# A change to a kernel

A Trainium2 kernel in raw Bass. Each change is traced through the code before it is run; then its result is given, and at the end why.

## The inputs

From the reference program:

~~~python
kernel_name = 'mk_gnn_resnorm_d4_gnn_r64_90af4f'
~~~

The reference program's inputs, by name, type and shape:

~~~text
x: float32 [50000, 128]
src: int32 [25000]
dst: int32 [25000]
edge_attr_128: float32 [25000, 128]
edge_weight: float32 [25000]
L0_gnn_weight: float32 [128, 128]
L0_gnn_bias: float32 [128]
L1_gnn_W: float32 [5, 128, 128]
L1_gnn_b: float32 [5, 128]
L1_gnn_gamma: float32 [5, 128]
L1_gnn_beta: float32 [5, 128]
L2_gnn_W: float32 [128, 128]
L2_gnn_b: float32 [128]
L2_gnn_We: float32 [128, 128]
L2_gnn_be: float32 [128]
L3_gnn_coeffs_t: float32 [3]
L3_gnn_lin_weight: float32 [3, 128, 128]
L3_gnn_lin_bias: float32 [3, 128]
L3_gnn_att_src: float32 [3, 1, 4, 32]
L3_gnn_att_dst: float32 [3, 1, 4, 32]
~~~

## The kernel

This version passes the check below. Parts that the changes do not touch are left out, as marked.

~~~python
import concourse.bass as bass
from concourse import mybir
from contextlib import ExitStack
F32, BF16, I32, U8 = mybir.dt.float32, mybir.dt.bfloat16, mybir.dt.int32, mybir.dt.uint8
ALU, ACT, AX = mybir.AluOpType, mybir.ActivationFunctionType, mybir.AxisListType
P, D = 128, 128
N, E = 50000, 25000
TE = 125
T = E // TE
GR = 4
U = 2 * GR
IT = T // U
TG = T // 2
NG = 5
RG = NG * GR
# ... lines 16 to 24 left out
NJ = 13
CHUNKS = NC_ // NJ
SLOTS = 3
# ... lines 28 to 31 left out
def build(nc, x0, src, dst, ea, ew, w0, b0, w1, b1, gamma, beta, w2, b2, we, be, coef, linw, linb, asrc, adst, out):
    assert CHUNKS % SLOTS == 0 and T * TE == E and IT * U == T and NI * NB * GR == T and NB % NG == 0 and NB % 2 == 0 and CHUNKS * NJ == NC_ and CHUNKS % 2 == 0
    ctx = ExitStack()
    def sb(name, shape, dt=F32):
        return ctx.enter_context(nc.sbuf_tensor(name, shape, dt))
    phase = []
    def sem(name):
        phase.append(nc.alloc_semaphore(name=name))
        return phase[-1]
    def end_phase():
        with nc.Block() as block:
            @block.gpsimd
            def _(pool):
                nc.clear_and_free_semaphores(phase)
        phase.clear()
    def sems(name, n):
        return [sem(f"{name}{i}") for i in range(n)]
    def pool_sems(name, n):
        return [ctx.enter_context(nc.semaphore(f"{name}{i}")) for i in range(n)]
    def dram(name, shape, dt=F32):
        return nc.dram_tensor(name, shape, dt).ap()
# ... lines 53 to 59 stand in the diff
        x1 = dram("x1", (N, D))
        x2n = dram("x2n", (N, D + 1))
        x3 = dram("x3", (N, D))
        xt_d = dram("xt_d", (N, D + 2 * HEADS))
        ad_d = dram("ad_d", (N, HEADS))
        lastpos = dram("lastpos", (N, 1), I32)
        pair_d = dram("pair_d", (T * P, 2))
        hi_d = dram("hi_d", (TG, P), U8)
        tabs = [dram(f"tab{i}", (POS, D)) for i in range(3)]
        big = sb("big", [P, T * (D + HEADS)])
        keyrow = sb("keyrow", [P, TP * P], U8)
        ident = sb("ident", [P, P])
        iota_f = sb("iota_f", [P, NC_ + 1])
        iota_h = sb("iota_h", [P, NC_ + 2], mybir.dt.float16)
        part_i = sb("part_i", [P, 1], I32)
        part_f = sb("part_f", [P, 1])
        ones = sb("ones", [P, P])
        minus_half = sb("minus_half", [P, NC_ + 1])
# ... lines 78 to 87 left out
        WR = sb("WR", [P, NG, GR * P])
# ... lines 89 to 96 left out
        G = sb("G", [P, RG, D + HEADS])
        Y = sb("Y", [P, RG, D])
# ... lines 99 to 102 left out
        UT = sb("UT", [P, GR, P])
        UO = sb("UO", [P, GR, P])
# ... lines 105 to 116 left out
        col = sb("col", [P, 8])
# ... lines 118 to 130 left out
        tt = sb("tt", [P, NJ])
        cf = sb("cf", [P, NG * P + GR * P])
        rows4 = sb("rows4", [4, 2 * D])
        PS = ctx.enter_context(nc.psum_tensor("PS", [P, 8, 4, P], F32))
        CAR, SUM, PA, PB, PC, ACC1, ACC2 = 0, 1, 3, 5, 7, 6, 7
        def bank(b, n=512):
            return PS[:, b, :, :].rearrange("p a b -> p (a b)")[:, 0:n]
        def steady(eng, *values):
            for v in values:
                if not isinstance(v, int):
                    eng.lower_val(v)
            eng.wait_ge(s_go, 1)
# ... lines 143 to 147 left out
        def link(eng, name, ins):
            s, v = chain[name]
            ins.then_inc(s, 1)
            chain[name] = (s, v + 1)
            eng.wait_ge(s, v + 1)
        s_dve, s_go = (ctx.enter_context(nc.semaphore(n)) for n in ("s_dve", "s_go"))
# ... lines 154 to 162 left out
        W3 = [big[0:TG, 4300 + P * k:4300 + P * k + P].bitcast(BF16).rearrange("p (g i) -> p g i", g=2) for k in range(3)]
        KEEP, VA, VB = [tview(k) for k in range(10, 13)]
        FA, FB = (big[0:TG, 5000 + 256 * k:5256 + 256 * k].rearrange("p (g i) -> p g i", g=2) for k in range(2))
# ... lines 166 to 168 left out
        s_ms, s_ld, s_id, s_tr, s_ky, s_tp, s_zf = (sem(n) for n in ("s_ms", "s_ld", "s_id", "s_tr", "s_ky", "s_tp", "s_zf"))
        s_tl, s_cr, s_cf, s_cs = (sem(n) for n in ("s_tl", "s_cr", "s_cf", "s_cs"))
        with nc.Block() as block:
            @block.sync
            def _(sp):
                sp.wait_ge(s_ms, 3)
                n = 0
                for g in range(2):
                    lo = g * TG * TE
                    for t_, v in ((DI, dst), (SI, src), (WF, ew)):
                        sp.dma_start(t_[:, g, 1:TE + 1],
                                     v[lo:lo + TG * TE].rearrange("(t e) -> t e", e=TE)).then_inc(s_ld, 16)
                        n += 1
                prev = dst[0:E].rearrange("(t e) -> t e", e=TE)
                with nc.allow_non_contiguous_dma(reason="one edge of each tile"):
                    sp.dma_start(DI[1:TG, 0, 0:1], prev[0:TG - 1, TE - 1:TE]).then_inc(s_ld, 16)
                    sp.dma_start(DI[:, 1, 0:1], prev[TG - 1:T - 1, TE - 1:TE]).then_inc(s_ld, 16)
                    sp.dma_start(DI[:, 0, TE + 1:TE + 2], prev[1:TG + 1, 0:1]).then_inc(s_ld, 16)
                    sp.dma_start(DI[0:TG - 1, 1, TE + 1:TE + 2], prev[TG + 1:T, 0:1]).then_inc(s_ld, 16)
                sp.wait_ge(s_ky, 1)
                sp.dma_start(keys_d.rearrange("(g t) i -> t g i", g=2), RT).then_inc(s_tp, 16)
                sp.wait_ge(s_tp, 16)
                flat = keys_d.rearrange("t i -> (t i)")
# ... lines 192 to 198 stand in the diff
                sp.wait_ge(s_cs, 96)
            @block.scalar
            def _(act):
                act.wait_ge(s_zf, 1)
                av = agg[0:TAIL0, :].rearrange("(p n) f -> p n f", n=NC_)
                zv = ZB.rearrange("p (n f) -> p n f", f=D)
                for c in range(CHUNKS):
                    act.dma_start(av[:, c * NJ:(c + 1) * NJ, :], zv).then_inc(s_zf, 16)
                act.dma_start(agg[TAIL0:N, :], ZB[0:TAIL, 0:D]).then_inc(s_zf, 16)
                act.wait_ge(s_zf, 1 + 16 * (CHUNKS + 1))
            @block.gpsimd
            def _(pool):
                pool.iota(iota_i, pattern=[[1, NC_ + 1]], base=0, channel_multiplier=0).then_inc(s_id, 1)
                pool.iota(part_i[:], pattern=[[0, 1]], base=0, channel_multiplier=1).then_inc(s_id, 1)
            @block.vector
            def _(dve):
                nc.vector.memset(ZB, 0.0).then_inc(s_zf, 1)
# ... lines 216 to 239 left out
                for g in range(2):
# ... lines 241 to 243 left out
                    nc.vector.tensor_scalar(PUT[:, g, :], DF[:, g, :], float(N), None, ALU.subtract)
# ... lines 245 to 256 left out
                nc.vector.memset(col[:], 0.0).then_inc(s_ky, 1)
                nc.vector.tensor_scalar(KP8[:, :, 2:TE + 2], endrow[:, :, e], -1.0, 1.0, ALU.mult, ALU.add)
                nc.vector.memset(FA, 0.0)
                nc.vector.memset(FB, 0.0)
# ... lines 261 to 264 left out
                for again in range(2):
                    for k, (f, v) in enumerate(((FA, VA), (FB, VB))):
# ... lines 267 to 273 left out
                    nc.vector.tensor_copy(tails[:, 0, :], FA[:, :, TE])
                    nc.vector.tensor_copy(tails[:, 1, :], FB[:, :, TE])
# ... lines 276 to 287 left out
                for k in range(3):
                    link(dve, "dve", nc.vector.tensor_copy(W3[k], VB))
                    if k < 2:
                        link(dve, "dve", nc.vector.tensor_copy(VA, W3[k]))
                        link(dve, "dve", nc.vector.tensor_tensor(VB, VB, VA, ALU.subtract))
# ... lines 293 to 296 left out
                for k, o in enumerate(outs):
# ... lines 298 to 311 left out
            def _(pe):
                pe.wait_ge(s_ky, 2)
                for k, v in enumerate((KT, WF, SF, DGI, PUT, endrow, SEL)):
# ... lines 315 to 317 left out
                for k in range(3):
                    for g in range(2):
                        ins = nc.tensor.matmul(bank(4 + k)[0:1, TG * g:TG * g + TG], tails[:, k, g:g + 1],
# ... lines 321 to 332 left out
        hi, lo = hip[:, :, 0:T], lop[:, :, 0:T]
# ... lines 334 to 341 left out
        s_w = sem("s_w")
        a_idx, a_lr, a_mask, a_row, a_aggT, a_aggC, a_y, a_yc, a_ch, a_hot, a_hist = (
            sem("a_" + n) for n in "idx lr mask row aggT aggC y yc ch hot hist".split())
# ... lines 345 to 366 left out
        def two_stages(eng, one, two, rest=lambda i, h: None):
            one(0, 0)
            rest(0, 0)
            with eng.Fori(0, IT - 1) as i:
# ... lines 371 to 382 left out
        with nc.Block() as block:
# ... lines 384 to 418 left out
            def _(dve):
# ... lines 420 to 423 left out
                link(dve, "dve", nc.vector.tensor_copy(hi, tmp_i))
                link(dve, "dve", nc.vector.scalar_tensor_tensor(lo, hi, -float(NC_), nod, ALU.mult, ALU.add))
                for op, lim, sg in ((ALU.is_lt, 0.0, 1.0), (ALU.is_ge, float(NC_), -1.0)):
                    link(dve, "dve", nc.vector.tensor_scalar(tmp, lo, lim, sg, op, ALU.mult))
                    link(dve, "dve", nc.vector.tensor_tensor(hi, hi, tmp, ALU.subtract))
                    link(dve, "dve", nc.vector.scalar_tensor_tensor(lo, tmp, float(NC_), lo, ALU.mult, ALU.add))
                link(dve, "dve", nc.vector.tensor_scalar(tail_m, nod, float(TAIL0), None, ALU.is_ge))
                link(dve, "dve", nc.vector.tensor_scalar(nod, nod, float(TAIL0), None, ALU.subtract))
                link(dve, "dve", nc.vector.tensor_tensor(nod, nod, hi, ALU.subtract))
                link(dve, "dve", nc.vector.tensor_tensor(nod, nod, tail_m, ALU.mult))
                link(dve, "dve", nc.vector.tensor_tensor(hi, hi, nod, ALU.add))
# ... lines 435 to 440 left out
                link(dve, "dve", nc.vector.tensor_scalar(edge_p[:, 2:3], edge_p[:, 0:1], 1.0, None, ALU.subtract))
                link(dve, "dve", nc.vector.tensor_scalar(hi, hi, edge_p[:, 0:1], edge_p[:, 2:3], ALU.mult, ALU.add))
# ... lines 443 to 481 left out
                nc.vector.tensor_copy(deg[:, 0, :], bank(ACC1, NCOL))
                nc.vector.tensor_copy(deg[:, 1, :], bank(ACC2, NCOL))
# ... lines 484 to 491 left out
            def _(pe):
                accs = [bank(a, NCOL) for a in (ACC1, ACC2)]
# ... lines 494 to 540 left out
        before = big[:, 2400:2400 + P]
        upto = big[:, 2600:2600 + P]
        s_rows, s_pre, s_lp, s_lps, s_ns = (sem(n) for n in ("s_rows", "s_pre", "s_lp", "s_lps", "s_ns"))
        EMPTY = (TE + 1) * T + T - 1
        with nc.Block() as block:
            @block.vector
            def _(dve):
# ... lines 548 to 550 left out
                nc.vector.tensor_reduce(col[:, 0:1], deg[:, 1, 0:NC_], AX.X, ALU.add)
# ... lines 552 to 554 left out
                link(dve, "dve", nc.vector.tensor_copy(col[:, 1:3], PS[:, 0, 0, 0:2]))
                nc.vector.tensor_scalar(qf, iota_f[:, 0:NCOL], 0.0, 1.0, ALU.mult, ALU.add)
                link(dve, "dve", nc.vector.tensor_copy(cum[:, NC_:NCOL], col[:, 2:3]))
                link(dve, "dve", nc.vector.tensor_tensor_scan(cum[:, 0:NC_], qf[:, 0:NC_], deg[:, 1, 0:NC_],
                                                             col[:, 1:2], ALU.mult, ALU.add))
                link(dve, "dve", nc.vector.tensor_scalar(cum, cum, 1.0, None, ALU.subtract))
# ... lines 561 to 565 left out
                link(dve, "dve", nc.vector.tensor_tensor(qf, qf, has, ALU.subtract))
# ... lines 567 to 586 left out
            def _(pe):
                pe.wait_ge(s_rows, 1)
                nc.tensor.matmul(PS[:, 0, 0, 0:1], before, col[:, 0:1], start=True, stop=True)
                nc.tensor.matmul(PS[:, 0, 0, 1:2], upto, deg[:, 1, NC_:NCOL], start=True, stop=False)
                nc.tensor.matmul(PS[:, 0, 0, 1:2], ones[:], col[:, 0:1], start=False, stop=True).then_inc(s_pre, 1)
# ... lines 592 to 612 left out
        def chunks(eng, slots=2):
            with eng.Fori(0, CHUNKS // slots) as i:
# ... lines 615 to 617 left out
        def areas(widths, at=0, slots=2):
            got = []
            for w in widths:
                got.append([big[:, at + s * NJ * w:at + (s + 1) * NJ * w].rearrange("p (n f) -> p n f", f=w)
                            for s in range(slots)])
                at += slots * NJ * w
            return got
        def one_ahead(eng, one, two):
            one(0, 0, 0)
            with eng.Fori(0, CHUNKS // SLOTS - 1) as i:
# ... lines 628 to 637 left out
        def ln_stats(dve, V, c, s, n, st, per=2):
# ... lines 639 to 641 left out
            ins.then_inc(st[s], 1)
            steady(dve, per * n + 1)
            dve.wait_ge(st[s], per * n + 1)
            for j in range(nj):
                ins = nc.vector.bn_aggr(mv[0:np_, s, j, :], st6[0:np_, j, :])
            ins.then_inc(st[s], 1)
        def ln_scale(pool, c, s, n, st, ps, ready):
            np_, nj = size(c)
            steady(pool, 2 * n + 2)
            pool.wait_ge(st[s], 2 * n + 2)
# ... lines 652 to 668 left out
        def ln_inverse(dve, c, s, n, rooted, fix, ready):
# ... lines 670 to 672 left out
            t = tt[0:np_, 0:nj]
# ... lines 674 to 685 left out
        def norm_pass(tag, loads, V, X, xw, into, make_v, extra_x=None, pe_part=None, prelude=None,
                      pool_part=None, after=None):
            ld, vr, rdy, done, stored, st, xtra, used, ps, rooted, fix = (sems(tag + n, SLOTS) for n in (
                "_ld", "_v", "_rdy", "_x", "_st", "_s", "_xt", "_us", "_ps", "_rt", "_fx"))
            pre = sem(tag + "_pre")
            with nc.Block() as block:
                @block.sync
                def _(sp):
                    if prelude:
                        prelude[0](sp, pre)
                    for c, s, n in chunks(sp, SLOTS):
                        np_, nj = size(c)
                        sp.wait_ge(vr[s], n)
                        for buf, t, w in loads:
                            sp.dma_start(buf[s][0:np_, 0:nj, :], chunk(t, c, w)).then_inc(ld[s], 16)
# ... lines 701 to 704 left out
                def _(dve):
                    if prelude:
                        dve.wait_ge(pre, prelude[1])
                    def to_stats(c, s, n):
                        steady(dve, 16 * len(loads) * (n + 1), n)
                        dve.wait_ge(ld[s], 16 * len(loads) * (n + 1))
# ... lines 711 to 713 left out
                        ln_stats(dve, V[s], c, s, n, st, 3 if pool_part else 2)
                    if pool_part:
                        def with_variance(c, s, n):
                            to_stats(c, s, n)
                            np_, nj = size(c)
                            dve.wait_ge(st[s], 3 * n + 2)
                            nc.vector.tensor_scalar(vv[0:np_, s, 0:nj], mv[0:np_, s, 0:nj, 1], EPS, None,
                                                    ALU.add).then_inc(st[s], 1)
# ... lines 722 to 726 left out
                def _(act):
                    def root(c, s, n):
                        np_, nj = size(c)
                        steady(act, 3 * n + 3, n)
                        act.wait_ge(st[s], 3 * n + 3)
# ... lines 732 to 755 left out
                def _(pool):
                    if pool_part:
                        pool_part(pool)
                    else:
                        for c, s, n in chunks(pool, SLOTS):
                            ln_scale(pool, c, s, n, st, ps, rdy)
# ... lines 762 to 764 left out
        m_sum = sem("m_sum")
# ... lines 766 to 786 left out
        g_got, g_cp = ctx.enter_context(nc.semaphore("g_got")), sem("g_cp")
# ... lines 788 to 802 left out
        l_w, l_wr, l_base, l_m, l_rows, l_keep, l_pad, l_first, l_bz, l_bv, l_wp = (
            sem("l_" + n) for n in "w wr base m rows keep pad first bz bv wp".split())
        l_ft, l_sc, l_bk, l_ev, l_dg, l_he, l_mu, l_lr, l_hl, l_hc, l_z, l_za, l_zc, l_xc, l_mk, l_bn, l_bn2, l_st, l_col, l_pw = (
            sem("l_" + n) for n in "ft sc bk ev dg he mu lr hl hc z za zc xc mk bn bn2 st col pw".split())
        l_tab, l_wc = sems("l_tab", NG), sems("l_wc", NG)
        S = [u[:].rearrange("p s f -> p (s f)") for u in UR]
        QR = cf[:, 0:NG * P].rearrange("p (r f) -> p r f", r=NG)
        BD = cf[:, NG * P:NG * P + GR * P]
# ... lines 811 to 822 left out
        def every_group(eng):
            with eng.Fori(0, NI) as i:
                for q in range(NB):
                    yield i, q
        def lagged(eng, one, two):
            one(0, 0)
            with eng.Fori(0, NI - 1) as i:
# ... lines 830 to 838 left out
        def stores_before(l, k, i, q):
            return 2 * NI * (round_of(l, k) + 1) + NB // NG * i + q // NG
        def is_last(i, q):
            return isinstance(i, int) and i == NI - 1 and q == NB - 1
        def weight_row(c):
            return WR[0:3, c, 0:GR * P // 2].bitcast(BF16)
        def l1_loads(sp, i, q):
            n = NB * i + q
            tile = n * GR
            c = q % NG
            sp.dma_start(weight_row(c), w_d[:, bass.ds(tile * P, GR * P)]).then_inc(l_wc[c], 16)
            sp.dma_start(QR[0:GR, c, :], q_d.rearrange("(t f) -> t f", f=P)[bass.ds(tile, GR), :]).then_inc(l_wc[c], 16)
        def l1_stores(sp, l, k):
            if k == 0:
                for q in range(NG):
                    l1_loads(sp, 0, q)
            def stored(i, q, load):
                sp.wait_ge(l_ev, group_no(l, k, i, q) + 3)
                sp.dma_start(rows_of(tab_out(k), (NB * i + q) * GR), group_of(Y, q % NG)).then_inc(l_tab[q % NG], 16)
                if load:
                    l1_loads(sp, i + (q + NG) // NB, (q + NG) % NB)
# ... lines 860 to 862 left out
            for q in range(NB):
                stored(NI - 1, q, k == 0 and q + NG < NB)
        def l1_gather(pool, l, k):
            stored = 16 * 2 * NI * (round_of(l, k) + 1)
            steady(pool, stored)
            for q in range(NG):
                pool.wait_ge(l_tab[q], stored)
            for t in range(T):
                n = t // GR
                if t % U == 0 and n >= NG - 1:
                    free = round_of(l, k) * GPR + n - NG + 4
# ... lines 874 to 879 left out
        flatY, flatG = Y[:].rearrange("p s f -> p (s f)"), G[:].rearrange("p s f -> p (s f)")
# ... lines 881 to 891 left out
        QF, QI, REST, HAS, GF = (flatG[:, T * k:T * k + T] for k in range(5))
        QI = QI.bitcast(I32)
        LOF = flatG[:, 5 * T:6 * T]
        G2 = flatG[:, 8 * T:9 * T].bitcast(I32)
        SELP = [v.rearrange("p (j k n) -> p j k n", j=2, k=2) for v in (
            flatG[:, 0:4 * T], flatG[:, 4 * T:8 * T], flatY[:, 4 * T:8 * T])]
        GS = flatY[:, 0:2 * T].rearrange("p (t k) -> p t k", k=2)
        WV = flatY[:, 2 * T:4 * T].rearrange("p (k t) -> p k t", k=2)
        rowbuf = cf[0:1]
        tile_keep = rowbuf[:, 0:T]
        run = rowbuf[:, T:3 * T + 2].rearrange("p (k t) -> p k t", k=2)
        AB = UT[0:TG].rearrange("p s f -> p (s f)").rearrange("p (g i k) -> p g i k", g=2, k=2)
        SAD = UO[0:TG].rearrange("p s f -> p (s f)").rearrange("p (k g i) -> p k g i", k=2, g=2)
        KPS, KP = (OT[0:TG].rearrange("p s f -> p (s f)")[:, 2 * P * b:2 * P * b + 2 * P]
                   .rearrange("p (g i) -> p g i", g=2) for b in range(2))
        A5 = KPS
        HI8 = HT[0:TG, 1, 0:P // 4].bitcast(U8)
        tail = HT[0:TG, 2, 0:6].rearrange("p (k g) -> p k g", g=2)
        cin1 = HT[0:TG, 2, 8:12].rearrange("p (k g) -> p k g", g=2)
        C3 = big[:, T * P:T * P + 3 * T].rearrange("p (k t) -> p k t", k=3)
        GP = flatG[:, 0:9 * T].rearrange("p (m k t) -> p m k t", m=3, k=3)
        part12 = HT[:, 3, 0:12]
        all12 = HT[:, 3, 16:28]
        rcols = HT[:, 3, 32:36]
        rr = HT[:, 3, 40:49].rearrange("p (m k) -> p m k", m=3)
# ... lines 917 to 928 stand in the diff
            rows_ab = AB.rearrange("p g i k -> p g (i k)")
            sp.dma_start(table, rows_ab).then_inc(o_st, 16)
            sp.wait_ge(o_h8, 1)
# ... lines 932 to 946 stand in the diff
                sp.wait_ge(o_en, g + 1)
                sp.dma_start(rows_of(tabs[2], GR * g), group_of(Y, g % NG)).then_inc(l_tab[g % NG], 16)
                if g + NG < GPR:
                    sp.wait_ge(l_xc, g + 1)
                    coefficient_rows(g + NG)
        def scalars_pool(pool):
            pool.wait_ge(o_idx, 1)
            for r in range(SR):
                pool.wait_ge(o_st, 16 * (r + 1))
                for t in range(TG, T):
                    pool.indirect_dma_start(GS[:, t, :], None, pair_d, bass.IndirectOffsetOnAxis(
                        ap=G2[:, t:t + 1], axis=0)).then_inc(o_got, 16)
        def scalars_dve(dve):
            e = slice(1, TE + 1)
            dve.wait_ge(o_ld, 32)
            for k in range(2):
                ins = nc.vector.tensor_copy(AB[:, :, :, k], SAD[:, k, :, :])
# ... lines 964 to 970 left out
            link(dve, "dve", nc.vector.tensor_tensor(QF, QF, HAS, ALU.subtract))
            link(dve, "dve", nc.vector.tensor_scalar(HAS, REST, float(T), None, ALU.is_ge))
            link(dve, "dve", nc.vector.tensor_tensor(QF, QF, HAS, ALU.add))
            nc.vector.memset(col[:, 7:8], 0.0).then_inc(o_hi, 1)
# ... lines 975 to 988 left out
            link(dve, "dve", nc.vector.tensor_copy(tile_keep, bank(5)[0:1, 0:T]))
# ... lines 990 to 995 left out
            def picked(r, n):
                dve.wait_ge(o_pg, HALF * r + n + 1)
                b = (HALF * r + n) % 3
                if HALF * r + n >= 3:
                    dve.wait_ge(o_rd, HALF * r + n - 2)
# ... lines 1001 to 1003 left out
            def added(r, n):
                dve.wait_ge(o_tt, HALF * r + n + 1)
                nc.vector.tensor_reduce(GS[:, 2 * n:2 * n + 2, :], SELP[(HALF * r + n) % 3], AX.X, ALU.add).then_inc(o_rd, 1)
            for r in range(SR):
# ... lines 1008 to 1012 left out
                for g in range(2):
# ... lines 1014 to 1016 left out
                    else:
                        link(dve, "dve", nc.vector.memset(col[:, 7:8], 0.0))
# ... lines 1019 to 1022 left out
                for k in range(2):
                    for g in range(2):
                        ins = nc.vector.tensor_tensor_scan(AB[:, g, e, k], KPS[:, g, e], PS[0:TG, 4, 2 * k + g, e],
                                                           0.0, ALU.mult, ALU.add)
                link(dve, "dve", ins)
                nc.vector.tensor_copy(tail[:, 0:2, :], AB[:, :, TE, :].rearrange("p g k -> p k g")).then_inc(o_tl, 1)
                dve.wait_ge(o_cr, 2 * r + 2)
                for k in range(2):
                    ins = nc.vector.tensor_tensor_scan(run[:, k, 1:T + 1], tile_keep, bank(5)[0:1, T * k:T * k + T],
                                                       0.0, ALU.mult, ALU.add)
                ins.then_inc(o_tl, 1)
                dve.wait_ge(o_cr, 2 * r + 3)
                link(dve, "dve", nc.vector.tensor_copy(cin1.rearrange("p k g -> p (k g)"), PS[0:TG, 6, 0, 0:4]))
                for k in range(2):
                    for g in range(2):
                        ins = nc.vector.scalar_tensor_tensor(AB[:, g, e, k], KP[:, g, e], cin1[:, k, g:g + 1],
                                                             AB[:, g, e, k], ALU.mult, ALU.add)
                ins.then_inc(o_ab, 1)
                dve.wait_ge(o_ab, r + 2)
                for k in range(2):
                    nc.vector.tensor_tensor(SAD[:, k, :, e], SAD[:, k, :, e], AB[:, :, e, k], ALU.add)
                if r < SR - 1:
# ... lines 1045 to 1050 stand in the diff
                PS[:, 4:6, :, :].rearrange("p b s c -> p (b s) c")[:, 0:6, 0:TG].rearrange("p (k g) c -> p k g c", g=2),
                EC.unsqueeze(1).to_broadcast([P, 3, 2, TG]), ALU.mult))
            for m in range(3):
                ins = nc.vector.tensor_tensor(GP[:, m, :, :], C3[:, m, :].unsqueeze(1).to_broadcast([P, 3, T]), C3,
                                              ALU.mult)
            link(dve, "dve", ins)
            nc.vector.tensor_reduce(part12[:, 0:3], C3, AX.X, ALU.add)
            nc.vector.tensor_reduce(part12[:, 3:12].rearrange("p (m k) -> p m k", m=3), GP, AX.X, ALU.add)
            nc.vector.memset(col[:, 7:8], 0.0).then_inc(o_sm, 1)
            dve.wait_ge(o_rt, 1)
            nc.vector.tensor_copy(all12, PS[:, 4, 0, 0:12])
            link(dve, "dve", nc.vector.tensor_copy(rcols[:, 0:3], PS[:, 4, 1, 0:3]))
            nc.vector.tensor_tensor(r1s, rcols[:, 0:3], all12[:, 0:3], ALU.mult)
            link(dve, "dve", nc.vector.tensor_tensor(rr, rcols[:, 0:3].unsqueeze(2).to_broadcast([P, 3, 3]),
                                                     rcols[:, 0:3].unsqueeze(1).to_broadcast([P, 3, 3]), ALU.mult))
            link(dve, "dve", nc.vector.tensor_tensor(rr, rr, all12[:, 3:12].rearrange("p (m k) -> p m k", m=3),
                                                     ALU.mult))
            for k in range(2):
                nc.vector.tensor_reduce(s12[:, k:k + 1], r1s, AX.X, ALU.add)
                nc.vector.tensor_reduce(s12[:, 2 + k:3 + k], rr.rearrange("p m k -> p (m k)"), AX.X, ALU.add)
            link(dve, "dve", nc.vector.memset(col[:, 7:8], 0.0))
            nc.vector.tensor_scalar(col[:, 0:1], s12[:, 0:1], 1.0 / N, None, ALU.mult)
            nc.vector.tensor_scalar(col[:, 1:2], s12[:, 2:3], 1.0 / N, None, ALU.mult).then_inc(l_st, 1)
            for g in range(GPR):
                dve.wait_ge(o_ex, g + 1)
                if g >= NG:
                    dve.wait_ge(l_tab[g % NG], 16 * (g // NG))
                nc.vector.tensor_copy(group_of(Y, g % NG), PS[:, 2 + g % 2, :, :]).then_inc(o_en, 1)
        def scalars_pe(pe):
            def to_columns():
                for k in range(2):
                    for g in range(2):
                        ins = nc.tensor.transpose(PS[:, 7, 2 * k + g, 0:TG], AB[:, g, :, k], ident[0:TG, 0:TG])
# ... lines 1084 to 1089 left out
            pe.wait_ge(l_rows, 1)
            for g in range(2):
                ins = nc.tensor.matmul(bank(5)[0:1, TG * g:TG * g + TG], tail[:, 2, g:g + 1], ident[0:TG, 0:TG],
                                       start=True, stop=True)
            ins.then_inc(o_cr, 1)
            for r in range(SR):
# ... lines 1096 to 1109 left out
                for k in range(2):
                    for g in range(2):
                        ins = nc.tensor.matmul(bank(5)[0:1, T * k + TG * g:T * k + TG * g + TG], tail[:, k, g:g + 1],
                                               ident[0:TG, 0:TG], start=True, stop=True)
                ins.then_inc(o_cr, 1)
                pe.wait_ge(o_tl, 2 * r + 3)
                for k in range(2):
                    for g in range(2):
                        ins = nc.tensor.matmul(PS[0:TG, 6, 0, 2 * k + g:2 * k + g + 1],
                                               run[:, k, TG * g:TG * g + TG], ones[0:1, 0:1], start=True, stop=True)
                ins.then_inc(o_cr, 1)
                if r < SR - 1:
                    pe.wait_ge(o_ab, r + 2)
                    to_columns()
            pe.wait_ge(o_co, 1)
            for k, v in enumerate((A5, SAD[:, 0, :, :], SAD[:, 1, :, :])):
                for g in range(2):
                    s = 2 * k + g
                    ins = nc.tensor.transpose(PS[:, 4 + s // 4, s % 4, 0:TG], v[:, g, :], ident[0:TG, 0:TG])
            ins.then_inc(o_c3, 1)
# ... lines 1130 to 1149 stand in the diff
        def scaled_identity(act, l, k, i, q):
            h, g = q % 2, group_no(l, k, i, q)
            steady(act, g + 1)
            act.wait_ge(l_ft, g + 1)
            act.wait_ge(l_sc, g + 1)
            for j in range(GR):
                ins = nc.scalar.activation(M[:, GR * h + j, :], ident[:], ACT.Copy,
                                           scale=wz[:, bass.ds((NB * i + q) * GR + j, 1)])
            ins.then_inc(l_dg, 1)
        def weighted_act(act, l, k):
            for i, q in every_group(act):
                scaled_identity(act, l, k, i, q)
        def turned_act(act, l):
            for i, q in every_group(act):
                h, n, g = q % 2, (l - 1) * GPR + NB * i + q, group_no(l, 0, i, q)
                steady(act, n + 1, g + 3, g + 1)
                act.wait_ge(l_za, n + 1)
                nc.scalar.activation(bank(ZB_[h]), zt_at((NB * i + q) * GR), ACT.Relu,
# ... lines 1168 to 1172 left out
        def kept_act(act, l):
# ... lines 1174 to 1178 left out
            def rows_out(i, q):
# ... lines 1180 to 1182 left out
                act.wait_ge(l_tab[q % NG], before)
                nc.scalar.copy(group_of(Y, q % NG), PS[:, BK_[q % 2], :, :]).then_inc(l_ev, 1)
# ... lines 1185 to 1188 left out
        def l1_pe(pe, l, k):
            def forward(i, q):
# ... lines 1191 to 1194 left out
                for j in range(GR):
                    s = GR * (q % NG) + j
                    pe.wait_ge(l_got[s], 16 * (2 * NI * round_of(l, k) + NB // NG * i + q // NG + 1))
# ... lines 1198 to 1203 left out
                if k == 0:
                    m = (l - 1) * GPR + n
                    pe.wait_ge(l_wc[q % NG], 32 * (NB // NG * NI * (l - 1) + NB // NG * i + q // NG + 1))
                    nc.tensor.matmul(bank(V_[h]), ones_h[:], weight_row(q % NG), start=True, stop=True).then_inc(l_wp, 1)
# ... lines 1208 to 1212 left out
            def backward(i, q):
# ... lines 1214 to 1216 left out
                if k == 0:
                    nc.tensor.matmul(bank(BK_[h]), QR[:, q % NG, :], BD, start=True, stop=False)
# ... lines 1219 to 1226 left out
        def l1_dve(dve, l, k):
            last = k == NL - 1
            def leaky_nodes(i, q):
# ... lines 1230 to 1232 left out
                nc.vector.scalar_tensor_tensor(HTR[q % 2][:].rearrange("p s f -> p (s f)"),
                                               zt_at((NB * i + q) * GR), lk[:, 2:3], bank(ZB_[q % 2]),
                                               ALU.mult, ALU.add).then_inc(l_hl, 1)
            def scanned(i, q):
# ... lines 1237 to 1239 left out
                if k == 0:
                    dve.wait_ge(l_he, n + 1)
                    nc.vector.scalar_tensor_tensor(half, bank(FT_[h]), lk[:, 2:3], half, ALU.mult,
# ... lines 1243 to 1247 left out
                    nc.vector.scalar_tensor_tensor(bank(V_[h]), half, lk[:, 3:4], bank(V_[h]), ALU.add,
# ... lines 1249 to 1259 left out
                nc.vector.tensor_tensor_scan(S[h], keyrow[:, bass.ds(tile * P, GR * P)],
                                             bank(V_[h] if k == 0 else FT_[h]), S[1 - h][:, GR * P - 1:GR * P],
                                             ALU.mult, ALU.add).then_inc(l_sc, 1)
                if last:
                    dve.wait_ge(l_sc, g + 3)
                    mk = HTR[h][:].rearrange("p s f -> p (s f)")
                    nc.vector.scalar_tensor_tensor(mk, keyrow[:, bass.ds(tile * P + 1, GR * P)], 1.0, S[h],
                                                   ALU.subtract, ALU.mult).then_inc(l_mk, 1)
# ... lines 1268 to 1270 left out
            def rows_out(i, q):
# ... lines 1272 to 1275 left out
                dve.wait_ge(l_tab[q % NG], 16 * stores_before(l, k, i, q))
                nc.vector.tensor_tensor(group_of(Y, q % NG), PS[:, BK_[h], :, :],
# ... lines 1278 to 1282 left out
        def totals(dve, l):
            dve.wait_ge(l_bn, GPR * l)
            nc.vector.memset(col[:, 5:6], 0.0)
            nc.vector.bn_aggr(mvL[:], stL[:].rearrange("p a b -> p (a b)")).then_inc(l_bn2, 1)
            dve.wait_ge(l_bn2, 3 * (l - 1) + 1)
            nc.vector.tensor_scalar(col[:, 0:1], mvL[:, 0:1], -float(POS) / N, None, ALU.mult)
            nc.vector.tensor_tensor(col[:, 4:5], mvL[:, 0:1], mvL[:, 0:1], ALU.mult).then_inc(l_bn2, 1)
            dve.wait_ge(l_bn2, 3 * (l - 1) + 2)
            nc.vector.tensor_tensor(col[:, 4:5], col[:, 4:5], mvL[:, 1:2], ALU.add).then_inc(l_bn2, 1)
            dve.wait_ge(l_bn2, 3 * (l - 1) + 3)
            nc.vector.tensor_scalar(col[:, 1:2], col[:, 4:5], float(POS) / N, None, ALU.mult).then_inc(l_st, 1)
        NCOEF = 7
        def inverse_deviation(pool, l):
            steady(pool, NCOEF * (l - 1) + 3)
            pool.wait_ge(l_col, NCOEF * (l - 1) + 3)
            nc.gpsimd.tensor_tensor(col[:, 3:4], col[:, 1:2], minus_half[:, 0:1], ALU.pow).then_inc(l_pw, 1)
        def coefficients(dve, l):
            v = NCOEF * (l - 1)
            dve.wait_ge(l_st, l)
            nc.vector.tensor_tensor(col[:, 2:3], col[:, 0:1], col[:, 0:1], ALU.mult).then_inc(l_col, 1)
            dve.wait_ge(l_col, v + 1)
            nc.vector.tensor_tensor(col[:, 1:2], col[:, 1:2], col[:, 2:3], ALU.subtract).then_inc(l_col, 1)
            dve.wait_ge(l_col, v + 2)
            nc.vector.tensor_scalar(col[:, 1:2], col[:, 1:2], EPS, None, ALU.add).then_inc(l_col, 1)
            dve.wait_ge(l_pw, l)
            nc.vector.tensor_tensor(scol[:], col[:, 3:4], gb[:, 0, bass.ds(l - 1, 1)], ALU.mult).then_inc(l_col, 1)
            dve.wait_ge(l_col, v + 4)
            nc.vector.tensor_tensor(col[:, 2:3], col[:, 0:1], scol[:], ALU.mult).then_inc(l_col, 1)
            dve.wait_ge(l_col, v + 5)
            nc.vector.tensor_tensor(tcol[:], gb[:, 1, bass.ds(l - 1, 1)], col[:, 2:3], ALU.subtract).then_inc(l_col, 1)
# ... lines 1313 to 1318 left out
        def over_layers(eng, program):
            program(0)
            with eng.Fori(1, NL) as l:
                program(l)
        s_gb, l_fin, l_rb = sem("s_gb"), sem("l_fin"), sem("l_rb")
        with nc.Block() as block:
            @block.sync
            def _(sp):
# ... lines 1327 to 1346 left out
                for q in range(NG):
# ... lines 1348 to 1350 left out
            def _(pool):
# ... lines 1352 to 1359 left out
                for q in range(NG):
                    pool.wait_ge(l_tab[q], 16 * 2 * NI * (NL * (NL - 1) + 1))
                pool.wait_ge(l_first, 16)
                pool.indirect_dma_start(G[:, 0, 0:D], None, tabs[2], bass.IndirectOffsetOnAxis(
                    ap=first_i[:, 0:1], axis=0)).then_inc(l_g0, 16)
            @block.vector
            def _(dve):
                dve.wait_ge(s_gb, 32)
                def layer(l):
                    if isinstance(l, int):
                        link(dve, "dve", nc.vector.tensor_scalar(mcol[:], PS[:, ACC1, 0, 0:1], 1.0 / N, None, ALU.mult))
                        nc.vector.tensor_scalar(HT[:, 0, :], ones[:], mcol[:, 0:1], None, ALU.mult).then_inc(l_base, 1)
                        dve.wait_ge(l_w, 32)
                        dve.wait_ge(l_m, 2)
                        nc.vector.tensor_copy(row_a[:], PS[:, PB, 0, :])
                        link(dve, "dve", nc.vector.tensor_copy(row_b[:], PS[:, PB, 1, :]))
                        nc.vector.tensor_scalar(rows4[:, 0:D], row_b[0:4, :], ident[0:4, 0:1], None, ALU.mult)
                        link(dve, "dve", nc.vector.tensor_scalar(rows4[:, D:2 * D], row_a[0:4, :], ident[0:4, 1:2],
                                                                 None, ALU.mult))
                        link(dve, "dve", nc.vector.tensor_tensor(rows4[:, 0:D], rows4[:, 0:D], rows4[:, D:2 * D],
# ... lines 1380 to 1385 stand in the diff
                        link(dve, "dve", nc.vector.memset(cf[:], 0.0))
                        for u in S:
                            link(dve, "dve", nc.vector.memset(u[:, GR * P - 1:GR * P], 0.0))
                        for sm in (l_ft, l_sc, l_bk, l_ev, l_z, l_za, l_zc):
                            credit(sm, 2)
                        credit(l_pad, 1)
                    else:
                        coefficients(dve, l)
                        dve.wait_ge(l_w, 32 * l + 32)
                        nc.vector.tensor_tensor(BD.rearrange("p (s f) -> p s f", f=D), wide(bias, P, GR),
                                                ident[:, 0:GR].unsqueeze(2).to_broadcast([P, GR, D]), ALU.mult)
                        nc.vector.tensor_scalar(HT[:, 0, :], ones[:], lk[:, 3:4], None, ALU.mult)
                        nc.vector.tensor_tensor(wplus[:], wmat[:], ident[:], ALU.add).then_inc(l_wr, 1)
                        dve.wait_ge(l_bz, l)
                        nc.vector.tensor_tensor(bias_z[:], PS[:, BK_[1], 0, :], bias[:], ALU.add).then_inc(l_bv, 1)
                        dve.wait_ge(l_bv, l)
                        for k in range(NL):
                            l1_dve(dve, l, k)
# ... lines 1404 to 1477 left out
        c_w, c_one, c_lc, c_idx, c_lr, c_mask, c_ch, c_row, c_sum, c_evac, c_cnt, c_root, c_inv, c_wm, c_t, c_y = (
            sem("c_" + n) for n in "w one lc idx lr mask ch row sum evac cnt root inv wm t y".split())
# ... lines 1480 to 1483 left out
        with nc.Block() as block:
# ... lines 1485 to 1526 left out
            def _(dve):
# ... lines 1528 to 1532 left out
                link(dve, "dve", nc.vector.tensor_copy(loc_cnt, bank(CNT, T)[0:1, :]))
# ... lines 1534 to 1606 left out
            def _(pe):
                pe.wait_ge(c_lc, 1)
                nc.tensor.matmul(bank(CNT, T)[0:1, :], ones[:, 0:1], lastc[:, 0:T], start=True, stop=True).then_inc(c_lc, 1)
# ... lines 1610 to 1650 left out
        W3 = big[:, at + 5 * D:at + 6 * D]
# ... lines 1652 to 1662 left out
        d_w, d_p, d_m, d_ready, d_r1, d_r1b = (sem("d_" + n) for n in "w p m ready r1 r1b".split())
        d_ld, d_x2y, d_st, d_ps, d_rdy, d_x3, d_o, d_sx, d_so = (sems("dd_" + n, SLOTS) for n in (
            "ld x2y st ps rdy x3 o sx so".split()))
        d_t, d_tc, d_z, d_v1, d_u, d_uc, d_q, d_oc = (sem("d_" + n) for n in "t tc z v1 u uc q oc".split())
# ... lines 1667 to 1673 left out
        with nc.Block() as block:
# ... lines 1675 to 1744 left out
            def _(dve):
                credit(d_t, 2 * QA)
                dve.wait_ge(d_w, 16 * 7)
                nc.vector.tensor_scalar(W3, LW[:, 0, :], CF[:, 0:1], None, ALU.mult)
                link(dve, "dve", nc.vector.tensor_scalar(A3, AC[:, :, 0], CF[:, 0:1], None, ALU.mult))
                for b in (1, 2):
                    nc.vector.scalar_tensor_tensor(W3, LW[:, b, :], CF[:, b:b + 1], W3, ALU.mult, ALU.add)
# ... lines 1752 to 1762 left out
                nc.vector.tensor_copy(col[:, 6:7], ones[:, 0:1]).then_inc(d_p, 1)
                dve.wait_ge(d_m, 1)
                nc.vector.tensor_copy(W3X, bank(PA, DX))
                nc.vector.tensor_copy(B3X, bank(PA + 1, DX)).then_inc(d_ready, 1)
# ... lines 1767 to 1793 left out
                def transformed(c, s, n):
                    np_, nj = size(c)
                    dve.wait_ge(d_so[s], 32 * n)
                    for q, js in groups(c, 3):
                        dve.wait_ge(d_q, before_chunk(c, QB) + q + 1)
                        ins = nc.vector.tensor_tensor(
                            O3[s][0:np_, js[0]:js[-1] + 1, :],
                            bank(6 + q % 2, 3 * DX).rearrange("p (j f) -> p j f", f=DX)[0:np_, 0:len(js), :],
# ... lines 1802 to 1858 left out
            def _(pe):
                pe.wait_ge(d_p, 1)
                nc.tensor.transpose(PS[:, PA, 0, :], W3, ident[:])
                nc.tensor.matmul(PS[:, PA, 1, 0:2 * HEADS], W3, IDA[:, D:DX], start=True, stop=True)
                nc.tensor.matmul(bank(PA + 1, DX), B3C, IDA, start=True, stop=True).then_inc(d_m, 1)
                pe.wait_ge(d_ready, 1)
                def two_steps(gs, turned, product):
                    for k, (q, js) in enumerate(gs):
# ... lines 1867 to 1888 left out
                def transform(c, s, n):
# ... lines 1890 to 1895 left out
                    def product(q, js):
# ... lines 1897 to 1900 left out
                        for j in js:
                            ins = nc.tensor.matmul(bank(6 + q % 2, 512)[0:np_, (j % 3) * DX:(j % 3 + 1) * DX],
# ... lines 1903 to 1912 left out
        GX = flatG[:, 0:U * DX].rearrange("p (s f) -> p s f", f=DX)
        e_idx, e_cp = sem("e_idx"), sem("e_cp")
# ... lines 1915 to 1961 left out
        f_al, f_t, f_v, f_tv, f_c, f_b, f_s, f_st, f_x, f_e = (sem("f_" + n) for n in "al t v tv c b s st x e".split())
        with nc.Block() as block:
            @block.vector
            def _(dve):
# ... lines 1966 to 1976 left out
                for back in range(2):
                    link(dve, "dve", nc.vector.tensor_scalar(pen[:], (endrow if back else newseg)[:], -BIG, None,
                                                             ALU.mult))
                    sl = slice(last, first - 1, -1) if back else slice(first, last + 1)
                    for rescan in range(2):
                        for g in range(2):
                            for q in range(HEADS):
                                o = FW[:, g, q, sl]
                                nc.vector.tensor_tensor_scan(
                                    o, pen[:, g, sl], (FW if back else ALT)[:, g, q, sl],
                                    cin[:, g, q:q + 1] if rescan else -BIG, ALU.add, ALU.max)
                        link(dve, "dve", nc.vector.memset(col[:, 7:8], 0.0))
                        if rescan:
                            continue
                        nc.vector.tensor_copy(tval[:], FW[:, :, :, (first if back else last)])
                        for q in range(HEADS):
                            nc.vector.tensor_reduce(tpen[:, :, q], pen[:, :, first:last + 1], AX.X, ALU.min)
                        nc.vector.memset(col[:, 7:8], 0.0).then_inc(f_v, 1)
                        dve.wait_ge(f_tv, back + 1)
                        link(dve, "dve", nc.vector.tensor_copy(run4[:, 0:2, :], PS[0:HEADS, 2:4, :, :].rearrange(
                            "p a b c -> p a (b c)")[:, :, 0:T]))
                        t_all = slice(T - 1, None, -1) if back else slice(0, T)
                        link(dve, "dve", nc.vector.tensor_tensor_scan(run4[:, 2, t_all], run4[:, 0, t_all],
                                                                     run4[:, 1, t_all], -BIG, ALU.add, ALU.max))
                        if back:
# ... lines 2002 to 2006 left out
                        dve.wait_ge(f_b, back + 1)
                        link(dve, "dve", nc.vector.tensor_copy(cin[:].rearrange("p g q -> p (g q)"),
                                                               PS[0:TG, 4, 0, 0:HG]))
                nc.vector.memset(col[:, 7:8], 0.0).then_inc(f_s, 1)
                dve.wait_ge(f_st, 1)
                for g in range(2):
                    for q in range(HEADS):
                        ins = nc.vector.tensor_tensor(AL[:, TG * g:TG * g + TG, q], AL[:, TG * g:TG * g + TG, q],
                                                      PS[:, 5 + g, q, 0:TG], ALU.subtract)
                ins.then_inc(f_x, 1)
            @block.tensor
            def _(pe):
# ... lines 2019 to 2023 left out
                for back in range(2):
                    pe.wait_ge(f_v, back + 1)
                    for k, v in enumerate((tpen, tval)):
                        for g in range(2):
                            ins = nc.tensor.transpose(bank(2 + k)[0:HEADS, TG * g:TG * g + TG], v[:, g, :],
                                                      ident[0:TG, 0:TG])
                    ins.then_inc(f_tv, 1)
                    pe.wait_ge(f_c, back + 1)
# ... lines 2032 to 2046 left out
        h_mask, h_lr, h_z, h_ch, h_row, h_sum, h_d, h_y = (sem("h_" + n) for n in "mask lr z ch row sum d y".split())
        h_put = pool_sems("h_put", U)
        def local_sum(jj):
            return bank((CAR, PB)[jj // 2])[0:1, XW * (jj % 2):XW * (jj % 2) + XW]
        with nc.Block() as block:
# ... lines 2052 to 2065 left out
            def _(dve):
# ... lines 2067 to 2093 left out
                def finished(i, h):
# ... lines 2095 to 2106 left out
                    nc.vector.tensor_tensor(
                        Y[:, GR * h:GR * h + GR, :].rearrange("p s (q c) -> p (s q) c", c=CH),
                        bank(SUM + h).rearrange("p (s c) -> p s c", c=CH),
# ... lines 2110 to 2157 left out
~~~

## The check

Each version is built for the chip and then run in the instruction-level simulator with its race detector on. The run must end, and the outputs must be finite and agree with the reference within bounds. A version can fail by a data race, a semaphore race, a deadlock, NaN or inf, wrong values, a read of memory that it has not written, or a refusal by the build. The simulator fills memory that was never written with NaN and refuses most reads of bytes that still belong to an earlier tile. The race detector takes semaphore waits and drains, with what follows from them, as order. Queue order serves between TensorE's matmuls and transposes, except in the row-tile case below; on another engine it does not order a compute instruction's write after an earlier compute instruction's read, whatever the distance. It also counts as data races, when nothing orders them, two engines on one PSUM bank and 32-partition quadrant, reads included; two matmuls from different row tiles of one tiling mode into one bank and quadrant; and two Pool instructions in which different Q7 cores both read or both write the same 16 partitions, the cores being counted from each operand's start partition. A wait on an engine's compute instruction covers its earlier compute instructions. Most reads of SBUF or PSUM bytes last written under another tensor's name are refused, padding included.

## Change 1, to the kernel above

~~~diff
--- before.py
+++ after.py
@@ -53,7 +53,9 @@
     with ctx:
         keys_d = dram("keys_d", (T, P), U8)
         keep_d = dram("keep_d", (T, P), U8)
-        coef_d = dram("coef_d", (3, T * P))
+        coef_d = dram("coef_d", (T * P,))
+        coef_b = dram("coef_b", (27, T * P), BF16)
+        rows_d = dram("rows_d", (9, D), BF16)
         w_d = dram("w_d", (3, T * P), BF16)
         q_d = dram("q_d", (T * P,))
         agg = dram("agg", (N, D))
@@ -192,7 +194,7 @@
                 sp.dma_start(keyrow[:, 0:T * P], flat.partition_broadcast(P)).then_inc(s_tp, 16)
                 sp.dma_start(keyrow[:, T * P:TP * P], flat[0:U * P].partition_broadcast(P)).then_inc(s_tp, 16)
                 sp.wait_ge(s_cf, 1)
-                for row, v in ((coef_d[0, :], FA), (q_d, FB), (w_d[0, :], W3[0]), (w_d[1, :], W3[1]), (w_d[2, :], W3[2])):
+                for row, v in ((coef_d, FA), (q_d, FB), (w_d[0, :], W3[0]), (w_d[1, :], W3[1]), (w_d[2, :], W3[2])):
                     sp.dma_start(row.rearrange("(g t i) -> t g i", g=2, i=P), v).then_inc(s_cs, 16)
                 sp.dma_start(keep_d.rearrange("(g t) i -> t g i", g=2), KP8).then_inc(s_cs, 16)
                 sp.wait_ge(s_tp, 48)
@@ -917,12 +919,31 @@
         r1s = HT[:, 3, 52:55]
         s12 = HT[:, 3, 56:60]
         (o_ld, o_ab, o_st, o_idx, o_got, o_hi, o_h8, o_hr, o_oh, o_ct, o_tb, o_pg, o_tt, o_v, o_vt, o_tl, o_cr,
-         o_co, o_cs, o_c3, o_sm, o_ex, o_rt, o_rd, o_en) = (
-            sem("o_" + n) for n in ("ld ab st idx got hi h8 hr oh ct tb pg tt v vt tl cr co cs c3 sm ex rt rd en").split())
+         o_co, o_cs, o_c3, o_sm, o_ex, o_rt, o_rd, o_en, o_rp, o_cb) = (
+            sem("o_" + n) for n in ("ld ab st idx got hi h8 hr oh ct tb pg tt v vt tl cr co cs c3 sm ex rt rd en rp cb").split())
         o_cf = sems("o_cf", NG)
         SR = NL - 1
+        CB = [flatY[0:TG, 384 * a:384 * a + 384].bitcast(BF16).rearrange("p (k g i) -> p k g i", k=3, g=2) for a in range(3)]
+        R3 = flatY[0:TG, 1152:1152 + 768].rearrange("p (k g i) -> p k g i", k=3, g=2)
+        H3 = flatG[0:TG, 1800:1800 + 768].rearrange("p (k g i) -> p k g i", k=3, g=2)
+        RP = WR[0:3, 0, 256:448].bitcast(BF16).rearrange("p (b f) -> p b f", b=3)
+        R27 = WR[0:27, 1, 256:320].bitcast(BF16)
+        RR, RH = (WR[0:3, k, 256:384] for k in (2, 3))
+        def C27(g):
+            return WR[0:27, g % NG, 0:256].bitcast(BF16)
+        def coefficient_parts(eng, b):
+            for a in range(3):
+                for k in range(3):
+                    eng.dma_start(coef_b[9 * b + 3 * a + k, :].rearrange("(g t i) -> t g i", g=2, i=P),
+                                  CB[a][:, k, :, :]).then_inc(o_cs, 16)
+        def split(dve, parts, value, back):
+            for a, part in enumerate(parts):
+                link(dve, "dve", nc.vector.tensor_copy(part, value))
+                if a < 2:
+                    link(dve, "dve", nc.vector.tensor_copy(back, part))
+                    link(dve, "dve", nc.vector.tensor_tensor(value, value, back, ALU.subtract))
         def scalars_sp(sp):
-            for k, row in enumerate((coef_d[0, :], q_d)):
+            for k, row in enumerate((coef_d, q_d)):
                 sp.dma_start(SAD[:, k, :, :], row.rearrange("(g t i) -> t g i", g=2, i=P)).then_inc(o_ld, 16)
             sp.wait_ge(o_ab, 1)
             table = pair_d.rearrange("(g t i) k -> t g (i k)", g=2, i=P)
@@ -932,15 +953,21 @@
             sp.dma_start(hi_d, HI8).then_inc(o_hr, 16)
             sp.wait_ge(o_hr, 16)
             sp.dma_start(HIR, hi_d.rearrange("t i -> (t i)").partition_broadcast(P)).then_inc(o_hr, 16)
+            sp.wait_ge(l_rows, 2)
+            sp.dma_start(rows_d.rearrange("(b k) f -> k b f", k=3), RP).then_inc(o_rp, 16)
+            sp.wait_ge(o_rp, 16)
+            for b in range(3):
+                for a in range(3):
+                    sp.dma_start(R27[9 * b + 3 * a:9 * b + 3 * a + 3, :], rows_d[3 * b:3 * b + 3, :]).then_inc(o_rp, 16)
             for r in range(1, SR):
                 sp.wait_ge(o_ab, r + 1)
                 sp.dma_start(table, rows_ab).then_inc(o_st, 16)
-            sp.wait_ge(o_co, 1)
-            for k, v in enumerate((A5, SAD[:, 0, :, :], SAD[:, 1, :, :])):
-                sp.dma_start(coef_d[k, :].rearrange("(g t i) -> t g i", g=2, i=P), v).then_inc(o_cs, 16)
-            sp.wait_ge(o_cs, 48)
+            sp.wait_ge(o_cb, 1)
+            for b in range(2):
+                coefficient_parts(sp, b)
+            sp.wait_ge(o_cs, 16 * 27)
             def coefficient_rows(g):
-                sp.dma_start(WR[0:3, g % NG, :], coef_d[0:3, GR * g * P:GR * (g + 1) * P]).then_inc(o_cf[g % NG], 16)
+                sp.dma_start(C27(g), coef_b[:, GR * g * P:GR * (g + 1) * P]).then_inc(o_cf[g % NG], 16)
             for g in range(NG):
                 coefficient_rows(g)
             for g in range(GPR):
@@ -1045,6 +1072,11 @@
                     dve.wait_ge(o_tb, r + 2)
                     nc.vector.tensor_copy(CT.rearrange("p (s t) -> p s t", s=4), PS[:, 7, :, 0:TG]).then_inc(o_ct, 1)
             nc.vector.tensor_copy(A5, AB[:, :, :, 0]).then_inc(o_co, 1)
+            link(dve, "dve", nc.vector.tensor_copy(R3[:, 0, :, :], AB[:, :, :, 0]))
+            link(dve, "dve", nc.vector.tensor_copy(R3[:, 1:3, :, :].rearrange("p k g i -> p (k g i)"),
+                                                   SAD.rearrange("p k g i -> p (k g i)")))
+            split(dve, CB, R3, H3)
+            nc.vector.memset(col[:, 5:6], 0.0).then_inc(o_cb, 1)
             dve.wait_ge(o_c3, 1)
             link(dve, "dve", nc.vector.tensor_tensor(
                 C3.rearrange("p k (g t) -> p k g t", g=2),
@@ -1130,20 +1162,23 @@
             pe.wait_ge(o_sm, 1)
             nc.tensor.matmul(PS[:, 4, 0, 0:12], ones[:], part12, start=True, stop=True)
             nc.tensor.transpose(PS[:, 4, 1, 0:3], rows4[0:3, 0:D], ident[0:3, 0:3]).then_inc(o_rt, 1)
+            pe.wait_ge(o_rp, 160)
             for g in range(GPR):
-                c = WR[0:3, g % NG, :]
+                c = C27(g)
                 pe.wait_ge(o_cf[g % NG], 16 * (g // NG) + 16)
                 if g >= 2:
                     pe.wait_ge(l_xc, g - 1)
                     pe.wait_ge(o_en, g - 1)
-                nc.tensor.matmul(bank(g % 2), rows4[0:3, 0:D], c, start=True, stop=True)
+                nc.tensor.matmul(bank(g % 2), R27, c, start=True, stop=True)
                 for j in range(GR):
-                    ins = nc.tensor.matmul(PS[:, 2 + g % 2, j, :], c[:, P * j:P * j + P], rows4[0:3, 0:D],
+                    ins = nc.tensor.matmul(PS[:, 2 + g % 2, j, :], c[:, P * j:P * j + P], R27,
                                            start=True, stop=True)
                 ins.then_inc(o_ex, 1)
             pe.wait_ge(l_xc, GPR)
             pe.wait_ge(o_en, GPR)
         def scalars_act(act):
+            act.wait_ge(o_cb, 1)
+            coefficient_parts(act, 2)
             for g in range(GPR):
                 act.wait_ge(o_ex, g + 1)
                 nc.scalar.copy(zt_at(GR * g), bank(g % 2)).then_inc(l_xc, 1)
@@ -1380,6 +1415,10 @@
                                                                  ALU.add))
                         nc.vector.scalar_tensor_tensor(rows4[:, 0:D], bias[0:4, :], ident[0:4, 2:3], rows4[:, 0:D],
                                                        ALU.mult, ALU.add).then_inc(l_rows, 1)
+                        dve.wait_ge(l_rows, 1)
+                        link(dve, "dve", nc.vector.tensor_copy(RR, rows4[0:3, 0:D]))
+                        split(dve, [RP[:, b, :] for b in range(3)], RR, RH)
+                        nc.vector.memset(col[:, 5:6], 0.0).then_inc(l_rows, 1)
                         scalars_dve(dve)
                         dve.wait_ge(l_keep, 16)
                         nc.vector.memset(keyrow[:, T * P:TP * P], 1.0)
~~~

### Trace

1. The diff, hunk by hunk.
 - DRAM: `coef_d` shrinks to (T*P,). New `coef_b` is (27, 25600) BF16 and new `rows_d` is (9, 128) BF16.
 - First phase: the store of FA goes to `coef_d` instead of `coef_d[0, :]`.
 - Scalars preamble: two semaphores, `o_rp` and `o_cb`. New views are CB, R3 (Y), H3 (G), and RP, R27, RR, RH, C27 (WR). New helpers are `coefficient_parts` and `split`.
 - `scalars_sp`: waits for `l_rows` 2, stores RP, makes nine loads into R27, stores the parts for b=0,1 and waits for `o_cs` 432. Coefficient rows are now 27 partitions of BF16.
 - `scalars_dve`: two copies, the split of R3 and a memset that increments `o_cb`.
 - `scalars_pe`: waits for `o_rp` 160; its matmuls use C27 and R27.
 - `scalars_act`: waits for `o_cb` and issues nine DMAs.
 - Layer 0 of DVE: copy to RR, split to RP, and `l_rows` raised to 2.

2. Sizes. T=200, TG=100, NG=5, GR=4, GPR=50.
 - Y is 20*128 = 2560 words per partition. CB[0..2] take words 0-384, 384-768 and 768-1152, each 768 bf16 = 3*2*128. R3 takes 1152-1920, 768 words.
 - G is 20*(128+HEADS), at least 2560 words. H3 ends at 2568, so at least 8 words beyond 2560 are needed, which any HEADS of 1 or more gives.
 - WR slots are 512 words. C27 uses 0-256 (512 bf16). RP uses 256-448 of slot 0 (384 bf16 = 3*128). R27 uses 256-320 of slot 1. RR and RH use 256-384 of slots 2 and 3. Nothing overlaps.

3. Do the 27 rows pair up? Coefficient row 9b+3a+k holds part a of coefficient k. RP[k,b,:] goes to `rows_d[3b+k]`, since the view is "(b k) f -> k b f". `R27[9 * b + 3 * a:9 * b + 3 * a + 3, :]` takes `rows_d[3b:3b+3]`, so R27 row 9b+3a+k is part b of row k. Summing over a and b gives the full product of each pair. Three bf16 parts carry about 24 bits, and PSUM accumulates in fp32. The k order is AB, SAD 0, SAD 1, as the old tuple had it. The values hold.

4. Layer-0 split. DVE waits for `l_rows` 1 before reading rows4, so the read follows its write. The RR copy is linked, and every copy and subtract in `split` is linked: RP[0], RH, RR, RP[1], RH, RR, RP[2]. The memset that raises `l_rows` to 2 issues after RP[2] has been waited for. PE's printed `pe.wait_ge(l_rows, 1)` is still met, and rows4 is not rewritten by the split. The memset of `col[:, 5:6]` touches a column that, in the printed code, nobody else reads.

5. Can SP block at `sp.wait_ge(l_rows, 2)`? DVE reaches the second increment before `scalars_dve(dve)`, and the preceding SP waits (`o_ab` 1, `o_h8` 1) depend on `scalars_dve`, which is later. So the value is already on its way. No cycle.

6. `rows_d` and R27. SP waits for `o_rp` 16 when only the RP store has been issued, so 16 means it has landed. Nine loads then give 16+144 = 160, which PE awaits. DMA order is taken from the full completion count, as the Trainium skill's DMA page demands. The destination partitions 9b+3a are odd starts, but only a DMA writes them, not a compute engine. PE reads R27 from partition 0.

7. R3 and its sources. Is SAD complete when copied? The last round's `nc.vector.tensor_tensor(SAD[:, k, :, e], ...)` is not linked itself. The first new copy reads only AB, already waited for through `o_ab`, and it is linked; a wait on it covers the earlier SAD adds. The second copy then reads SAD safely. Every column of AB and SAD is filled: SAD by full-row DMAs, AB by the full copy from SAD.

8. What did those bytes hold? Words 0-400 of Y are GS, 400-800 WV, 800-1600 SELP[2]. SELP is read by DVE's `tensor_reduce`; linked instructions such as the `cin1` copy come later on DVE, so those reads are finished. GS and WV feed the values that arrive in bank 4, which the last scan consumes. The exact `o_got` and `o_vt` waits are in lines left out, as are the homes of EC, HIR and CT (881-891). On the printed lines the dataflow of the last round is over: `o_cr` 2r+3 comes after that scan. H3 starts at 1800, just past GP and G2, which end at 9T = 1800.

9. `split(dve, CB, R3, H3)`: shapes are all [100,3,2,128], both SBUF inputs of the subtract start at partition 0, and all instructions are linked. The `o_cb` memset follows the wait on CB[2].
 - A5 and SAD are not altered, so PE's transposes after `o_co` read the same data, read against read.

10. The stores on two queues. Is the `o_cs` count ambiguous? SP issues 18 and ACT 9, total 27*16 = 432, and the only wait is 432, the sum of all. It cannot pass with any part missing. A smaller wait would have been faulty; none exists. ACT has no earlier work in `scalars_act`, and its `o_cb` wait depends on DVE only. SP's 432 needs ACT, ACT needs DVE, DVE does not need ACT before `o_cb`, and what it needs of SP is issued before SP's own wait for `o_cb`. No cycle.

11. Overwriting CB. DVE's row copies write Y from g=0 on, over CB[0]. They wait for `o_ex` 1, PE's matmul waits for `o_cf[0]` 16, and SP issues that load only after `o_cs` 432. So all 27 reads of CB, ACT's nine included, are done.

12. The group loop. g=0: `coef_b[:, 0:512]` into WR[0:27,0,0:256], `o_cf[0]`=16. g=7: slot 2, PE waits for 16*1+16 = 32; the load was issued after `o_en` 3 and `l_xc` 3, i.e. after both evacuations of group 2, whose `o_ex` comes after the last matmul of that group. g=49: slot 4, 160. Loading slot 1 leaves R27 intact, being in words 256-320. Afterwards `l1_loads` writes weight rows only after SP has seen `o_en` 50.

13. Matmul legality. `bank(g % 2)` gets lhsT [27,128] and rhs [27,512], both bf16, 512 fp32 columns in one bank. The row form has lhsT [27,128] and rhs [27,128]. K=27 stays within one 32-row strip from partition 0, so the row tile is uniform. The bank protections by `l_xc` and `o_en` g-1 are unchanged.

14. Weighing. No fault stands on the printed lines. The riskiest new access is ACT's DMA reads of CB in Y, against DVE's later writes of Y; `sp.wait_ge(o_cs, 16 * 27)` before any coefficient load closes it. The residue is the unseen placement of EC or another live view inside Y or G, still read after the split. The forecast is a pass.

Verdict before the run: it passes the check (chance of passing: 82 in 100).

### Result

The version passed the check. It also gave the right result on a Trainium2 chip.

## Why change 1 passed

A near version failed with a data race:

~~~text
RaceCondition: Single-core race (core 0)
READ(UO) without proper synchronization with prior op WRITE(UO) which is DVE instruction #3184, but this READ is only synchronized with DVE instructions through #3183.
Prior Instruction I-9902 : DVE TensorTensor wait:S[o_ab]>=5 out=[dt.float32@UO_set+1:[[512, 100], [128, 2], [1, 125]]] in=[dt.float32@UO_set+1:[[512, 100], [128, 2], [1, 125]], dt.float32@UT_set+2:[[512, 100], [256, 2], [2, 125]]] op=AluOpType.add 
Current Instruction I-9906 : DVE TensorCopy out=[dt.float32@Y_set+1408:[[2560, 100], [1, 512]]] in=[dt.float32@UO_set:[[512, 100], [1, 512]]]  update:S[s_dve]++1
~~~

From that version to this one:

~~~diff
--- before.py
+++ after.py
@@ -1073,5 +1073,5 @@
                     nc.vector.tensor_copy(CT.rearrange("p (s t) -> p s t", s=4), PS[:, 7, :, 0:TG]).then_inc(o_ct, 1)
             nc.vector.tensor_copy(A5, AB[:, :, :, 0]).then_inc(o_co, 1)
-            nc.vector.tensor_copy(R3[:, 0, :, :], AB[:, :, :, 0])
+            link(dve, "dve", nc.vector.tensor_copy(R3[:, 0, :, :], AB[:, :, :, 0]))
             link(dve, "dve", nc.vector.tensor_copy(R3[:, 1:3, :, :].rearrange("p k g i -> p (k g i)"),
                                                    SAD.rearrange("p k g i -> p (k g i)")))
~~~

The place most easily broken is the read of `SAD` by the second new copy. The last round's adds, `nc.vector.tensor_tensor(SAD[:, k, :, e], ...)`, carry no increment, and the copy into `R3[:, 1:3, :, :]` reads all of `SAD`, a view of UO. What keeps it right is `link(dve, "dve", nc.vector.tensor_copy(R3[:, 0, :, :], AB[:, :, :, 0]))`: DVE waits on a later compute instruction of its own, and by the check's stated rule a wait on an engine's compute instruction covers its earlier compute instructions.

The near version dropped only that link. Its message names the pair: I-9902, the TensorTensor add writing UO, and I-9906, the TensorCopy reading UO into Y at offset 1408, which is 1152 + 256, so `R3[:, 1:3]`. The read was synchronized only through #3183, while the write was #3184. Queue order on DVE did not serve; the vector page likewise says the DRAIN does not make a same-engine read-after-write safe, with stale reads measured on trn2. Whether this pair would read stale on the chip is not run; three instructions, the `k = 1` add, the A5 copy and the `R3[:, 0]` copy, stand between them (I-9903 to I-9905), and that page says one intervening DVE op removes the staleness it measured.

The trace in hindsight. The forecast was right. Step 7 decided it: it asked whether the unlinked `SAD` adds were covered and closed on the linked first copy, the exact line the near version lacked. Recounts agree: 27 increments make 432, `o_rp` reaches 16 + 144 = 160, `R3` spans 1152 to 1920. Step 8 rested on left-out lines for the `o_got` and `o_vt` waits and the homes of EC, HIR and CT, and step 14 kept that as its residue; the pass settles this for the simulator, and the reported chip result agrees. Step 14 ranked ACT's DMA reads of `CB` as riskiest, while the near version broke at the step 7 read.

To carry over. When a DVE copy is added after unsignalled DVE writes, find the wait on a later DVE compute instruction, or the explicit drain, that covers those writes before the copy reads them; a link on an unrelated copy may be that wait.
